# A change to a kernel

A Trainium2 kernel in Tile. Each change is traced through the code before it is run; then its result is given, and at the end why.

## The inputs

From the reference program:

~~~python
kernel_name = 'mk_conv_preact_d1_conv_nchw32_a35970'
def setup_inputs(seed: int = 0):
    np.random.seed(seed)
    _w = jnp.asarray
    def _rec_inputs():
        import jax
        import jax.numpy as jnp
        _gk = jax.random.key(seed)
        x = -0.0002928 + 1 * jax.random.normal(jax.random.fold_in(_gk, 1), (8, 32, 128, 128), jnp.float32)
        return x
    x = _rec_inputs()
    def _L0_conv_setup():
        import jax, jax.numpy as jnp
        import numpy as np
        key = jax.random.key(seed)
        k1, k2, k3 = jax.random.split(key, 3)
        x = jax.random.normal(k1, (8, 32, 128, 128), dtype=jnp.float32)
        weight = jax.random.normal(k2, (32, 32, 3, 3), dtype=jnp.float32)
        bias = jax.random.normal(k3, (32,), dtype=jnp.float32)
        return {'x': x, 'weight': weight, 'bias': bias, 'stride': 1, 'padding': 1}
    _L0_conv_all = _L0_conv_setup()
    _L0_conv_in = {k: v for k, v in _L0_conv_all.items() if k in ('weight', 'bias', )}
    del _L0_conv_all
    return {
        "x": x,
        "L0_conv_weight": _L0_conv_in["weight"],
        "L0_conv_bias": _L0_conv_in["bias"],
    }
~~~

## The kernel

This version passes the check below.

~~~python
import concourse.bass as bass
from concourse import mybir
F32 = mybir.dt.float32
AF = mybir.ActivationFunctionType
ALU = mybir.AluOpType
P = 128
EPS = 1e-5
FFT = 256
STATS = 8
BANK = 512
NSIGN = 8
LANDED = 16
class Queues:
    def __init__(self, nc):
        self.nc = nc
        self.names = {"pe": nc.tensor, "dve": nc.vector, "act": nc.scalar, "pool": nc.gpsimd, "sp": nc.sync}
        self.sems = {}
        self.done = {}
        self.seen = {name: {} for name in self.names}
        for name in self.names:
            if name != "sp":
                self.sems[name] = nc.alloc_semaphore(f"done_{name}")
                self.done[name] = 0
    def semaphore(self, name):
        self.sems[name] = self.nc.alloc_semaphore(name)
        self.done[name] = 0
    def _learn(self, name, token):
        for of, value in token.items():
            self.seen[name][of] = max(self.seen[name].get(of, 0), value)
    def __call__(self, name, emit, *needs, mark=False, adds=None):
        engine, seen = self.names[name], self.seen[name]
        waits = {}
        for token, of in needs:
            if seen.get(of, 0) < token[of]:
                waits[of] = max(waits.get(of, 0), token[of])
        for token, of in needs:
            self._learn(name, token)
        waits = list(waits.items())
        for of, value in waits[:-1]:
            engine.wait_ge(self.sems[of], value)
        op = emit(engine)
        if waits:
            of, value = waits[-1]
            op.wait_op(self.sems[of], value, "sem-ge")
        if adds is not None:
            of, by = adds, LANDED
        elif mark:
            of, by = name, 1
        else:
            return None
        op.then_inc(self.sems[of], by)
        self.done[of] += by
        return {**seen, of: self.done[of]}, of
def conv_preact_kernel(nc: bass.Bass, x: bass.AP, wb: bass.AP, out: bass.AP):
    NPAIR, _, _, H, W = x.shape
    B = 2 * NPAIR
    C = P // 4
    LO = (FFT - 2 * H) // 4 - 1
    N = H - LO
    ROWS = 11
    NCHUNK = N // ROWS
    NSTAT = H // STATS
    def sbuf(name, *shape):
        return nc.alloc_sbuf_tensor(name, list(shape), F32).ap()
    def psum(name, *shape):
        return nc.alloc_psum_tensor(name, list(shape), F32).ap()
    put = Queues(nc)
    pairs = [sbuf(f"x{pair}", P, 2, H, W) for pair in range(NPAIR)]
    xts = [pairs[img // 2][:, img % 2] for img in range(B)]
    wb_sb = sbuf("wb_sb", C, 9 * C + 4 * (1 + NSIGN))
    loaded = {}
    def load(to, of):
        name = f"load{len(put.sems)}"
        put.semaphore(name)
        return put("sp", lambda sp: sp.dma_start(to, of), adds=name)
    for img in range(2):
        loaded[img] = []
        for half in range(2):
            rows = slice(half * H // 2, (half + 1) * H // 2)
            loaded[img].append((rows.stop, load(xts[img][:, rows, :], x[0, :, img, rows, :])))
            if img == 0 and half == 0:
                weights_in = load(wb_sb, wb)
    for img in range(2):
        loaded[2 + img] = [(H, load(xts[2 + img], x[1, :, img]))]
    for pair in range(2, NPAIR):
        loaded[2 * pair] = loaded[2 * pair + 1] = [(H, load(pairs[pair], x[pair]))]
    def rows_in(img, last):
        return [token for k, (_, token) in enumerate(loaded[img]) if k == 0 or loaded[img][k - 1][0] < last]
    pair = sbuf("pair", P, P // 2, 2)
    w_sb = sbuf("w_sb", P, 4 * P)
    eps = sbuf("eps", P, 1)
    avg = sbuf("avg", P, P)
    warm = sbuf("warm", P, 1)
    pair_ok = put("pool", lambda e: e.memset(pair, 0.125), mark=True)
    for step, base in ((-1, 0), (1, 1)):
        pair_ok = put(
            "pool",
            lambda e: e.affine_select(
                out=pair, in_=pair, pattern=[[2 * step, P // 2], [0, 2]], base=base,
                channel_multiplier=-step, compare_op=ALU.is_ge, fill=0.0,
            ),
            pair_ok, mark=True,
        )
    w_zero = put("pool", lambda e: e.memset(w_sb, 0.0), mark=True)
    eps_ok = put("dve", lambda e: e.memset(eps, EPS * FFT * FFT), mark=True)
    pair2 = pair.rearrange("p a b -> p (a b)")
    sums = put(
        "dve", lambda e: e.tensor_add(avg[:, 0 : 2 * C], pair2[:, 0 : 2 * C], pair2[:, 2 * C : 4 * C]),
        pair_ok, mark=True,
    )
    sums = put(
        "dve", lambda e: e.tensor_add(avg[:, 2 * C : 3 * C], avg[:, 0:C], avg[:, C : 2 * C]), sums, mark=True
    )
    for k in (0, 1, 3):
        avg_ok = put(
            "dve", lambda e: e.tensor_copy(avg[:, k * C : (k + 1) * C], avg[:, 2 * C : 3 * C]), sums, mark=True
        )
    put("act", lambda e: e.activation(warm, eps, AF.Sqrt), eps_ok)
    bs_sb = sbuf("bs_sb", P, 1 + NSIGN)
    bias_sb, signs = bs_sb[:, 0:1], bs_sb[:, 1:]
    taps = wb_sb[:, 0 : 9 * C].rearrange("p (a b o) -> p a b o", a=3, b=3)
    w6 = w_sb.rearrange("p (dr dc r q o) -> p dr dc r q o", dr=2, dc=2, r=2, q=2)
    places = {
        0: ((0, slice(0, 1), slice(2, 3)), (1, slice(0, 2), slice(0, 2))),
        1: ((0, slice(0, 2), slice(1, 3)), (1, slice(1, 2), slice(0, 1))),
    }
    def spread(to, of):
        return put("act", lambda e: e.activation(to, of, AF.Identity), weights_in, w_zero, mark=True)
    for q in range(4):
        rin, cin = q // 2, q % 2
        to = slice(q * C, (q + 1) * C)
        of = 9 * C + q * (1 + NSIGN)
        bias_ok = spread(bs_sb[to, :], wb_sb[:, of : of + 1 + NSIGN])
        for dr, r, a in places[rin]:
            for dc, c, b in places[cin]:
                w_ok = spread(w6[to, dr, dc, r, c, :], taps[:, a, b, :])
    gs = [sbuf(f"g{k}", P, N, N) for k in range(2)]
    stats = [sbuf(f"stats{img}", P, NSTAT, 6) for img in range(B)]
    mvs = [sbuf(f"mv{k}", P, 2) for k in range(B)]
    terms = [sbuf(f"terms{k}", P, NSIGN + 1) for k in range(B)]
    squares = [sbuf(f"square{k}", P, NSIGN - 1) for k in range(B)]
    variances = [sbuf(f"var{k}", P, 2) for k in range(B)]
    stds = [sbuf(f"std{k}", P, 1) for k in range(B)]
    rstds = [sbuf(f"rstd{k}", P, 2) for k in range(B)]
    pss = [psum(f"ps{k}", P, NCHUNK, BANK) for k in range(2)]
    ps_ms = psum("ps_m", P, BANK)
    ps_w = psum("ps_w", P, BANK)
    stats_ok, terms_ok, group_ok, means_read, normal, conv_ok, biased, added = {}, {}, {}, {}, {}, {}, {}, {}
    warm_ok = None
    def take_stats(img):
        for s in range(NSTAT):
            stats_ok[img] = put(
                "dve",
                lambda e: e.bn_stats(
                    stats[img][:, s, :],
                    xts[img][:, STATS * s : STATS * (s + 1), :].rearrange("p h w -> p (h w)"),
                ),
                *rows_in(img, STATS * (s + 1)), mark=s == NSTAT - 1,
            )
    def aggregate(img):
        mv, t = mvs[img], terms[img]
        mv_ok = put(
            "dve", lambda e: e.bn_aggr(mv, stats[img].rearrange("p n s -> p (n s)")), stats_ok[img], mark=True
        )
        put("act", lambda e: e.activation(t[:, 0:NSIGN], signs, AF.Identity, scale=mv[:, 0:1]), mv_ok, bias_ok)
        terms_ok[img] = put(
            "act",
            lambda e: e.activation(t[:, NSIGN:], mv[:, 1:2], AF.Identity, bias=eps, scale=float(FFT * FFT)),
            mark=True,
        )
    def group(img):
        group_ok[img] = put(
            "pe",
            lambda e: e.matmul(ps_ms[:, 0 : NSIGN + 1], avg, terms[img], start=True, stop=True),
            terms_ok[img], avg_ok, *means_read.get(img - 1, ()), mark=True,
        )
    def normalize(img):
        xt, g, var, std, rstd = xts[img], gs[img % 2], variances[img], stds[img], rstds[img]
        square_ok = put(
            "act",
            lambda e: e.activation(squares[img], ps_ms[:, 1:NSIGN], AF.Square, accum_out=var[:, 0:1]),
            group_ok[img], mark=True,
        )
        copied = put(
            "dve", lambda e: e.tensor_copy(var[:, 1:2], ps_ms[:, NSIGN : NSIGN + 1]), square_ok, mark=True
        )
        std_ok = put(
            "act", lambda e: e.activation(std, var[:, 0:1], AF.Sqrt, bias=var[:, 1:2]), square_ok, copied, mark=True
        )
        rstd_ok = put("dve", lambda e: e.reciprocal(rstd[:, 0:1], std), std_ok, mark=True)
        shift_ok = put(
            "act",
            lambda e: e.activation(rstd[:, 1:2], ps_ms[:, 0:1], AF.Identity, scale=rstd[:, 0:1]),
            rstd_ok, mark=True,
        )
        means_read[img] = (copied, shift_ok)
        normal[img] = []
        for rows in (slice(0, ROWS + 1), slice(ROWS + 1, N)):
            normal[img].append(
                put(
                    "act",
                    lambda e: e.activation(
                        g[:, rows, :], xt[:, LO + rows.start : LO + rows.stop, LO:W], AF.Identity,
                        bias=rstd[:, 1:2], scale=rstd[:, 0:1],
                    ),
                    shift_ok, *rows_in(img, H), *conv_ok.get(img - 2, ()), mark=True,
                )
            )
    def add_bias(img):
        xt = xts[img]
        low = xt[:, N:H, :].rearrange("p h w -> p (h w)")
        right = xt[:, 0:N, N:W]
        free = [*normal[img]] + ([warm_ok] if img == 0 else [])
        biased[img] = [
            put("act", lambda e: e.activation(part, part, AF.Identity, bias=bias_sb), *free, mark=True)
            for part in (low, right)
        ]
    def multiply(img, n):
        g = gs[img % 2]
        ps = pss[img % 2][:, n, 0 : ROWS * N].rearrange("p (r w) -> p r w", w=N)
        for k in range(4):
            dr, dc = k // 2, k % 2
            rows = min(ROWS, N - dr - n * ROWS)
            top = n * ROWS + dr
            needs = [w_ok, normal[img][min(n, 1)]] + added.get(img - 2, [])
            ok = put(
                "pe",
                lambda e: e.matmul(
                    ps[:, 0:rows, 0 : N - dc], w_sb[:, k * P : (k + 1) * P],
                    g[:, top : top + rows, dc:N],
                    start=(k == 0), stop=(k == 3),
                ),
                *needs, mark=k == 3,
            )
        conv_ok[img] = [ok]
    def add(img, first, last):
        part = xts[img][:, first * ROWS : last * ROWS, 0:N].rearrange("p (n r) w -> p n r w", r=ROWS)
        ps = pss[img % 2][:, first:last, 0 : ROWS * N].rearrange("p n (r w) -> p n r w", w=N)
        ok = put(
            "dve",
            lambda e: e.scalar_tensor_tensor(part, in0=ps, scalar=bias_sb, in1=part, op0=ALU.add, op1=ALU.add),
            *conv_ok[img], bias_ok, mark=True,
        )
        added.setdefault(img, []).append(ok)
    put.semaphore("stored")
    def store(to, of, *needs):
        return put("sp", lambda sp: sp.dma_start(to, of), *needs, adds="stored")
    def finished(*imgs):
        return [token for img in imgs for token in (*biased[img], *added[img])]
    def keep_warm(first, times):
        piece = xts[0][:, first : first + STATS, :].rearrange("p h w -> p (h w)")
        for _ in range(times):
            ok = put(
                "pe", lambda e: e.matmul(ps_w, avg, piece, start=True, stop=True),
                avg_ok, *rows_in(0, H), mark=True,
            )
        return ok
    keep_warm(H // 2, 2)
    take_stats(0)
    aggregate(0)
    group(0)
    warm_ok = keep_warm(0, 1)
    normalize(0)
    add_bias(0)
    take_stats(1)
    for img in range(B):
        more = img + 1 < B
        multiply(img, 0)
        multiply(img, 1)
        if more:
            aggregate(img + 1)
        if img:
            add(img - 1, 0, NCHUNK)
            if img == 2 or img == 4:
                store(out[img // 2 - 1], pairs[img // 2 - 1], *finished(img - 2, img - 1))
            elif img > 4:
                store(out[(img - 1) // 2, :, (img - 1) % 2], xts[img - 1], *finished(img - 1))
        if more:
            group(img + 1)
            normalize(img + 1)
            add_bias(img + 1)
        multiply(img, 2)
        if img + 2 < B:
            take_stats(img + 2)
    xt, to = xts[B - 1], out[NPAIR - 1, :, 1]
    store(to[:, N:H, :], xt[:, N:H, :], biased[B - 1][0])
    add(B - 1, 0, 2)
    add(B - 1, 2, NCHUNK)
    stored = store(to[:, 0:N, :], xt[:, 0:N, :], biased[B - 1][1], *added[B - 1])
    seen = {**put.seen["sp"]}
    for of, value in stored[0].items():
        seen[of] = max(seen.get(of, 0), value)
    assert all(seen.get(of, 0) == done for of, done in put.done.items()), (seen, put.done)
    nc.sync.wait_ge(put.sems["stored"], put.done["stored"])
    numbers = sorted(sem.num for sem in put.sems.values())
    assert numbers == list(range(numbers[0], numbers[0] + len(numbers)))
    nc.sync.sem_clear(range(numbers[0], numbers[-1] + 1))
def kernel(x, L0_conv_weight, L0_conv_bias):
    import numpy as np
    import concourse.bacc as bacc
    from concourse.bass_utils import run_bass_kernel_spmd
    x = np.asarray(x)
    B, C, H, W = x.shape
    weight = np.asarray(L0_conv_weight)
    bits = [(-1.0) ** (np.arange(4 * C) // k % 2) for k in (2 * C, C, 1)]
    signs = -np.ones((4 * C, NSIGN), x.dtype)
    for k in range(1, NSIGN):
        signs[:, k] = FFT * np.prod([b for j, b in enumerate(bits) if k >> j & 1], axis=0)
    arrays = {
        "x_dram": np.ascontiguousarray(
            x.reshape(B // 2, 2, C, H // 2, 2, W // 2, 2).transpose(0, 4, 6, 2, 1, 3, 5)
        ).reshape(B // 2, 4 * C, 2, H // 2, W // 2),
        "wb_dram": np.concatenate(
            [
                weight.transpose(1, 2, 3, 0).reshape(C, 9 * C),
                np.concatenate(
                    [np.broadcast_to(np.asarray(L0_conv_bias).reshape(C, 1), (4, C, 1)),
                     signs.reshape(4, C, NSIGN)],
                    axis=2,
                ).transpose(1, 0, 2).reshape(C, 4 * (1 + NSIGN)),
            ],
            axis=1,
        ),
    }
    nc = bacc.Bacc("TRN2", target_bir_lowering=False, num_devices=1)
    args = [
        nc.dram_tensor(name, a.shape, mybir.dt.from_np(a.dtype), kind="ExternalInput").ap()
        for name, a in arrays.items()
    ]
    shape = arrays["x_dram"].shape
    args.append(nc.dram_tensor("out_dram", shape, F32, kind="ExternalOutput").ap())
    conv_preact_kernel(nc, *args)
    r = run_bass_kernel_spmd(nc, [arrays], core_ids=[0])
    out = np.asarray(r.results[0]["out_dram"]).reshape(B // 2, 2, 2, C, 2, H // 2, W // 2)
    return np.ascontiguousarray(out.transpose(0, 4, 3, 5, 1, 6, 2)).reshape(B, C, H, W)
~~~

## The check

Each version is built for the chip and then run in the instruction-level simulator with its race detector on. The run must end, and the outputs must be finite and agree with the reference within bounds. A version can fail by a data race, a semaphore race, a deadlock, NaN or inf, wrong values, a read of memory that it has not written, or a refusal by the build. The simulator fills memory that was never written with NaN and refuses most reads of bytes that still belong to an earlier tile. Tile gives a tile its slot at its first write; tiles of one tag take their slots in the order in which the code first writes them, while other ready work may be reordered; a deadlock over slots is found when the kernel is built. The race detector takes semaphore waits and drains, with what follows from them, as order. Queue order serves between TensorE's matmuls and transposes, except in the row-tile case below; on another engine it does not order a compute instruction's write after an earlier compute instruction's read, whatever the distance. It also counts as data races, when nothing orders them, two engines on one PSUM bank and 32-partition quadrant, reads included; two matmuls from different row tiles of one tiling mode into one bank and quadrant; and two Pool instructions in which different Q7 cores both read or both write the same 16 partitions, the cores being counted from each operand's start partition. A wait on an engine's compute instruction covers its earlier compute instructions. Most reads of SBUF or PSUM bytes last written under another tensor's name are refused, padding included.

## Change 1, to the kernel above

~~~diff
--- before.py
+++ after.py
@@ -6,9 +6,8 @@
 P = 128
 EPS = 1e-5
 FFT = 256
-STATS = 8
+FILL = 8
 BANK = 512
-NSIGN = 8
 LANDED = 16
 class Queues:
     def __init__(self, nc):
@@ -17,6 +16,7 @@
         self.sems = {}
         self.done = {}
         self.seen = {name: {} for name in self.names}
+        self.kept = None
         for name in self.names:
             if name != "sp":
                 self.sems[name] = nc.alloc_semaphore(f"done_{name}")
@@ -29,6 +29,14 @@
             self.seen[name][of] = max(self.seen[name].get(of, 0), value)
     def __call__(self, name, emit, *needs, mark=False, adds=None):
         engine, seen = self.names[name], self.seen[name]
+        if name == "pe" and self.kept is not None:
+            self.kept.append((emit, [(of, token[of]) for token, of in needs if seen.get(of, 0) < token[of]], mark))
+            for token, of in needs:
+                self._learn(name, token)
+            if not mark:
+                return None
+            self.done[name] += 1
+            return {**seen, name: self.done[name]}, name
         waits = {}
         for token, of in needs:
             if seen.get(of, 0) < token[of]:
@@ -51,6 +59,45 @@
         op.then_inc(self.sems[of], by)
         self.done[of] += by
         return {**seen, of: self.done[of]}, of
+    def emit_loop(self, times, steps):
+        kept, self.kept = self.kept, None
+        size = len(kept) // times
+        assert size * times == len(kept)
+        rounds = [kept[k * size : (k + 1) * size] for k in range(times)]
+        seen, plan = {}, []
+        for place in range(size):
+            waits = {}
+            for k in range(times):
+                assert rounds[k][place][2] == rounds[0][place][2]
+                for of, value in rounds[k][place][1]:
+                    value -= k * steps[of]
+                    if value > seen.get(of, 0):
+                        seen[of] = waits[of] = value
+            plan.append(waits)
+        for waits in plan:
+            for of, value in waits.items():
+                assert 0 < value and value + (times - 1) * steps[of] <= self.done[of], (of, value)
+        engine = self.names["pe"]
+        values, at = {}, {}
+        for of in steps:
+            first = next(plan[place][of] for place in range(size) if of in plan[place])
+            values[of] = engine.alloc_register(f"value_{of}")
+            at[of] = first
+            engine.reg_mov(values[of], at[of])
+        begin = dict(at)
+        with engine.Fori(0, times):
+            for place in range(size):
+                emit, _, mark = rounds[0][place]
+                for of, value in plan[place].items():
+                    if value != at[of]:
+                        engine.reg_add(values[of], values[of], value - at[of])
+                        at[of] = value
+                    engine.wait_ge(self.sems[of], values[of])
+                op = emit(engine)
+                if mark:
+                    op.then_inc(self.sems["pe"], 1)
+            for of in steps:
+                engine.reg_add(values[of], values[of], begin[of] + steps[of] - at[of])
 def conv_preact_kernel(nc: bass.Bass, x: bass.AP, wb: bass.AP, out: bass.AP):
     NPAIR, _, _, H, W = x.shape
     B = 2 * NPAIR
@@ -59,7 +106,6 @@
     N = H - LO
     ROWS = 11
     NCHUNK = N // ROWS
-    NSTAT = H // STATS
     def sbuf(name, *shape):
         return nc.alloc_sbuf_tensor(name, list(shape), F32).ap()
     def psum(name, *shape):
@@ -67,7 +113,7 @@
     put = Queues(nc)
     pairs = [sbuf(f"x{pair}", P, 2, H, W) for pair in range(NPAIR)]
     xts = [pairs[img // 2][:, img % 2] for img in range(B)]
-    wb_sb = sbuf("wb_sb", C, 9 * C + 4 * (1 + NSIGN))
+    wb_sb = sbuf("wb_sb", C, 2, 9 * C)
     loaded = {}
     def load(to, of):
         name = f"load{len(put.sems)}"
@@ -79,19 +125,23 @@
             rows = slice(half * H // 2, (half + 1) * H // 2)
             loaded[img].append((rows.stop, load(xts[img][:, rows, :], x[0, :, img, rows, :])))
             if img == 0 and half == 0:
-                weights_in = load(wb_sb, wb)
+                weights_in = load(wb_sb[:, :, 0 : 6 * C + 1], wb)
     for img in range(2):
         loaded[2 + img] = [(H, load(xts[2 + img], x[1, :, img]))]
     for pair in range(2, NPAIR):
         loaded[2 * pair] = loaded[2 * pair + 1] = [(H, load(pairs[pair], x[pair]))]
     def rows_in(img, last):
         return [token for k, (_, token) in enumerate(loaded[img]) if k == 0 or loaded[img][k - 1][0] < last]
+    NUMBERS = 8 * H * W
     pair = sbuf("pair", P, P // 2, 2)
     w_sb = sbuf("w_sb", P, 4 * P)
     eps = sbuf("eps", P, 1)
     avg = sbuf("avg", P, P)
     warm = sbuf("warm", P, 1)
-    pair_ok = put("pool", lambda e: e.memset(pair, 0.125), mark=True)
+    bias_sb = sbuf("bias_sb", P, 1)
+    pilots = [sbuf(f"pilot{k}", P, 1) for k in range(2)]
+    eps_ok = put("pool", lambda e: e.memset(eps, EPS * FFT * FFT), mark=True)
+    pair_ok = put("pool", lambda e: e.memset(pair, 1.0 / NUMBERS), mark=True)
     for step, base in ((-1, 0), (1, 1)):
         pair_ok = put(
             "pool",
@@ -101,101 +151,114 @@
             ),
             pair_ok, mark=True,
         )
-    w_zero = put("pool", lambda e: e.memset(w_sb, 0.0), mark=True)
-    eps_ok = put("dve", lambda e: e.memset(eps, EPS * FFT * FFT), mark=True)
     pair2 = pair.rearrange("p a b -> p (a b)")
     sums = put(
-        "dve", lambda e: e.tensor_add(avg[:, 0 : 2 * C], pair2[:, 0 : 2 * C], pair2[:, 2 * C : 4 * C]),
+        "pool", lambda e: e.tensor_add(avg[:, 0 : 2 * C], pair2[:, 0 : 2 * C], pair2[:, 2 * C : 4 * C]),
         pair_ok, mark=True,
     )
     sums = put(
-        "dve", lambda e: e.tensor_add(avg[:, 2 * C : 3 * C], avg[:, 0:C], avg[:, C : 2 * C]), sums, mark=True
+        "pool", lambda e: e.tensor_add(avg[:, 2 * C : 3 * C], avg[:, 0:C], avg[:, C : 2 * C]), sums, mark=True
     )
     for k in (0, 1, 3):
         avg_ok = put(
-            "dve", lambda e: e.tensor_copy(avg[:, k * C : (k + 1) * C], avg[:, 2 * C : 3 * C]), sums, mark=True
-        )
+            "pool", lambda e: e.tensor_copy(avg[:, k * C : (k + 1) * C], avg[:, 2 * C : 3 * C]), sums, mark=True
+        )
+    none_ok = put("pool", lambda e: e.memset(wb_sb[:, 0, 6 * C + 1 :], 0.0), mark=True)
     put("act", lambda e: e.activation(warm, eps, AF.Sqrt), eps_ok)
-    bs_sb = sbuf("bs_sb", P, 1 + NSIGN)
-    bias_sb, signs = bs_sb[:, 0:1], bs_sb[:, 1:]
-    taps = wb_sb[:, 0 : 9 * C].rearrange("p (a b o) -> p a b o", a=3, b=3)
-    w6 = w_sb.rearrange("p (dr dc r q o) -> p dr dc r q o", dr=2, dc=2, r=2, q=2)
-    places = {
-        0: ((0, slice(0, 1), slice(2, 3)), (1, slice(0, 2), slice(0, 2))),
-        1: ((0, slice(0, 2), slice(1, 3)), (1, slice(1, 2), slice(0, 1))),
-    }
-    def spread(to, of):
-        return put("act", lambda e: e.activation(to, of, AF.Identity), weights_in, w_zero, mark=True)
-    for q in range(4):
-        rin, cin = q // 2, q % 2
-        to = slice(q * C, (q + 1) * C)
-        of = 9 * C + q * (1 + NSIGN)
-        bias_ok = spread(bs_sb[to, :], wb_sb[:, of : of + 1 + NSIGN])
-        for dr, r, a in places[rin]:
-            for dc, c, b in places[cin]:
-                w_ok = spread(w6[to, dr, dc, r, c, :], taps[:, a, b, :])
     gs = [sbuf(f"g{k}", P, N, N) for k in range(2)]
-    stats = [sbuf(f"stats{img}", P, NSTAT, 6) for img in range(B)]
-    mvs = [sbuf(f"mv{k}", P, 2) for k in range(B)]
-    terms = [sbuf(f"terms{k}", P, NSIGN + 1) for k in range(B)]
-    squares = [sbuf(f"square{k}", P, NSIGN - 1) for k in range(B)]
-    variances = [sbuf(f"var{k}", P, 2) for k in range(B)]
-    stds = [sbuf(f"std{k}", P, 1) for k in range(B)]
-    rstds = [sbuf(f"rstd{k}", P, 2) for k in range(B)]
+    sums = [sbuf(f"sums{k}", P, 2, 2) for k in range(2)]
+    unused = sbuf("unused", P, H * W)
+    origins = [sbuf(f"origin{img}", P, 1) for img in range(B)]
+    squares = [sbuf(f"square{img}", P, 1) for img in range(B)]
+    variances = [sbuf(f"var{img}", P, 1) for img in range(B)]
+    stds = [sbuf(f"std{img}", P, 1) for img in range(B)]
+    rstds = [sbuf(f"rstd{img}", P, 2) for img in range(B)]
     pss = [psum(f"ps{k}", P, NCHUNK, BANK) for k in range(2)]
     ps_ms = psum("ps_m", P, BANK)
     ps_w = psum("ps_w", P, BANK)
-    stats_ok, terms_ok, group_ok, means_read, normal, conv_ok, biased, added = {}, {}, {}, {}, {}, {}, {}, {}
-    warm_ok = None
-    def take_stats(img):
-        for s in range(NSTAT):
-            stats_ok[img] = put(
-                "dve",
-                lambda e: e.bn_stats(
-                    stats[img][:, s, :],
-                    xts[img][:, STATS * s : STATS * (s + 1), :].rearrange("p h w -> p (h w)"),
-                ),
-                *rows_in(img, STATS * (s + 1)), mark=s == NSTAT - 1,
-            )
-    def aggregate(img):
-        mv, t = mvs[img], terms[img]
-        mv_ok = put(
-            "dve", lambda e: e.bn_aggr(mv, stats[img].rearrange("p n s -> p (n s)")), stats_ok[img], mark=True
-        )
-        put("act", lambda e: e.activation(t[:, 0:NSIGN], signs, AF.Identity, scale=mv[:, 0:1]), mv_ok, bias_ok)
-        terms_ok[img] = put(
+    first_ok, pilot_ok, origin_ok, sums_ok, group_ok, means_read = {}, {}, {}, {}, {}, {}
+    normal, conv_ok, biased, added = {}, {}, {}, {}
+    def take_first(img):
+        first_ok[img] = put(
+            "pool", lambda e: e.tensor_copy(pilots[img % 2], xts[img][:, 0, 0:1]),
+            *rows_in(img, 1), *([pilot_ok[img - 2]] if img > 1 else []), mark=True,
+        )
+    def pilot(img):
+        pilot_ok[img] = put(
+            "pe", lambda e: e.matmul(ps_w[:, 0:1], avg, pilots[img % 2], start=True, stop=True),
+            first_ok[img], avg_ok, *([origin_ok[img - 1]] if img else []), mark=True,
+        )
+    def parts(img):
+        return [slice(0, H // 2), slice(H // 2, H)] if img == 0 else [slice(0, H)]
+    def sum_up(img):
+        sums_ok.setdefault(img, [])
+        for k, rows in enumerate(parts(img)):
+            piece = xts[img][:, rows, :].rearrange("p h w -> p (h w)")
+            sums_ok[img].append(
+                put(
+                    "dve",
+                    lambda e: e.tensor_reduce(sums[img % 2][:, k, 0:1], piece, mybir.AxisListType.X, ALU.add),
+                    *rows_in(img, rows.stop), *([group_ok[img - 2]] if img > 1 else []), mark=True,
+                )
+            )
+    def pilot_back(img):
+        origin_ok[img] = put(
             "act",
-            lambda e: e.activation(t[:, NSIGN:], mv[:, 1:2], AF.Identity, bias=eps, scale=float(FFT * FFT)),
-            mark=True,
-        )
+            lambda e: e.activation(origins[img], ps_w[:, 0:1], AF.Identity, scale=-float(NUMBERS // 8)),
+            pilot_ok[img], mark=True,
+        )
+    def sum_squares(img):
+        sums_ok.setdefault(img, [])
+        for k, rows in enumerate(parts(img)):
+            piece = xts[img][:, rows, :].rearrange("p h w -> p (h w)")
+            sums_ok[img].append(
+                put(
+                    "act",
+                    lambda e: e.activation(
+                        unused[:, rows.start * W : rows.stop * W], piece, AF.Square, bias=origins[img],
+                        accum_out=sums[img % 2][:, k, 1:2],
+                    ),
+                    origin_ok[img], *rows_in(img, rows.stop), *([group_ok[img - 2]] if img > 1 else []), mark=True,
+                )
+            )
     def group(img):
-        group_ok[img] = put(
-            "pe",
-            lambda e: e.matmul(ps_ms[:, 0 : NSIGN + 1], avg, terms[img], start=True, stop=True),
-            terms_ok[img], avg_ok, *means_read.get(img - 1, ()), mark=True,
-        )
-    def normalize(img):
-        xt, g, var, std, rstd = xts[img], gs[img % 2], variances[img], stds[img], rstds[img]
+        last = len(parts(img)) - 1
+        for k in range(last + 1):
+            group_ok[img] = put(
+                "pe",
+                lambda e, k=k: e.matmul(ps_ms[:, 0:2], avg, sums[img % 2][:, k, :], start=(k == 0), stop=(k == last)),
+                *sums_ok[img], avg_ok, *means_read.get(img - 1, ()), mark=k == last,
+            )
+    def take_std(img, between=lambda: None):
         square_ok = put(
             "act",
-            lambda e: e.activation(squares[img], ps_ms[:, 1:NSIGN], AF.Square, accum_out=var[:, 0:1]),
-            group_ok[img], mark=True,
-        )
-        copied = put(
-            "dve", lambda e: e.tensor_copy(var[:, 1:2], ps_ms[:, NSIGN : NSIGN + 1]), square_ok, mark=True
-        )
+            lambda e: e.activation(squares[img], ps_ms[:, 0:1], AF.Square, bias=origins[img]),
+            group_ok[img], origin_ok[img], mark=True,
+        )
+        var_ok = put(
+            "dve",
+            lambda e: e.tensor_scalar(variances[img], ps_ms[:, 1:2], squares[img], None, op0=ALU.subtract),
+            square_ok, mark=True,
+        )
+        between()
         std_ok = put(
-            "act", lambda e: e.activation(std, var[:, 0:1], AF.Sqrt, bias=var[:, 1:2]), square_ok, copied, mark=True
-        )
-        rstd_ok = put("dve", lambda e: e.reciprocal(rstd[:, 0:1], std), std_ok, mark=True)
+            "act",
+            lambda e: e.activation(stds[img], variances[img], AF.Sqrt, bias=eps, scale=float(FFT * FFT)),
+            var_ok, mark=True,
+        )
+        rstd_ok = put("dve", lambda e: e.reciprocal(rstds[img][:, 0:1], stds[img]), std_ok, mark=True)
         shift_ok = put(
-            "act",
-            lambda e: e.activation(rstd[:, 1:2], ps_ms[:, 0:1], AF.Identity, scale=rstd[:, 0:1]),
+            "dve",
+            lambda e: e.tensor_scalar(
+                rstds[img][:, 1:2], ps_ms[:, 0:1], rstds[img][:, 0:1], -1.0, op0=ALU.mult, op1=ALU.mult
+            ),
             rstd_ok, mark=True,
         )
-        means_read[img] = (copied, shift_ok)
+        means_read[img] = (shift_ok,)
+    def normalize(img):
+        xt, g, rstd = xts[img], gs[img % 2], rstds[img]
         normal[img] = []
-        for rows in (slice(0, ROWS + 1), slice(ROWS + 1, N)):
+        for rows in (slice(0, ROWS + 1), slice(ROWS + 1, N)) if img == 0 else (slice(0, N),):
             normal[img].append(
                 put(
                     "act",
@@ -203,16 +266,16 @@
                         g[:, rows, :], xt[:, LO + rows.start : LO + rows.stop, LO:W], AF.Identity,
                         bias=rstd[:, 1:2], scale=rstd[:, 0:1],
                     ),
-                    shift_ok, *rows_in(img, H), *conv_ok.get(img - 2, ()), mark=True,
+                    *means_read[img], *rows_in(img, H), *conv_ok.get(img - 2, ()), mark=True,
                 )
             )
     def add_bias(img):
         xt = xts[img]
         low = xt[:, N:H, :].rearrange("p h w -> p (h w)")
         right = xt[:, 0:N, N:W]
-        free = [*normal[img]] + ([warm_ok] if img == 0 else [])
+        free = [*normal[img], *sums_ok[img], bias_ok] + ([warm_ok] if img == 0 else [])
         biased[img] = [
-            put("act", lambda e: e.activation(part, part, AF.Identity, bias=bias_sb), *free, mark=True)
+            put("pool", lambda e: e.tensor_scalar(part, part, bias_sb, None, op0=ALU.add), *free, mark=True)
             for part in (low, right)
         ]
     def multiply(img, n):
@@ -222,10 +285,10 @@
             dr, dc = k // 2, k % 2
             rows = min(ROWS, N - dr - n * ROWS)
             top = n * ROWS + dr
-            needs = [w_ok, normal[img][min(n, 1)]] + added.get(img - 2, [])
+            needs = [normal[img][min(n, len(normal[img]) - 1)]] + added.get(img - 2, [])
             ok = put(
                 "pe",
-                lambda e: e.matmul(
+                lambda e, k=k, dc=dc, rows=rows, top=top: e.matmul(
                     ps[:, 0:rows, 0 : N - dc], w_sb[:, k * P : (k + 1) * P],
                     g[:, top : top + rows, dc:N],
                     start=(k == 0), stop=(k == 3),
@@ -247,41 +310,75 @@
         return put("sp", lambda sp: sp.dma_start(to, of), *needs, adds="stored")
     def finished(*imgs):
         return [token for img in imgs for token in (*biased[img], *added[img])]
-    def keep_warm(first, times):
-        piece = xts[0][:, first : first + STATS, :].rearrange("p h w -> p (h w)")
+    def keep_warm(first, times, *needs):
+        piece = xts[0][:, first : first + FILL, :].rearrange("p h w -> p (h w)")
         for _ in range(times):
             ok = put(
                 "pe", lambda e: e.matmul(ps_w, avg, piece, start=True, stop=True),
-                avg_ok, *rows_in(0, H), mark=True,
+                *rows_in(0, H), *needs, mark=True,
             )
         return ok
-    keep_warm(H // 2, 2)
-    take_stats(0)
-    aggregate(0)
+    take_first(0)
+    pilot(0)
+    pilot_back(0)
+    keep_warm(H // 2, 2, origin_ok[0])
+    sum_up(0)
+    sum_squares(0)
+    taps = wb_sb.rearrange("p t k -> p (t k)")[:, 0 : 15 * C].rearrange("p (a b o) -> p a b o", a=5, b=3)
+    w5 = w_sb.rearrange("p (dr dc r k) -> p dr dc r k", dr=2, dc=2, r=2)
+    places = {
+        0: ((0, slice(0, 1), slice(2, 3)), (1, slice(0, 2), slice(0, 2))),
+        1: ((0, slice(0, 2), slice(1, 3)), (1, slice(1, 2), slice(0, 1))),
+    }
+    w_zero = put("pool", lambda e: e.memset(w_sb, 0.0), mark=True)
+    for q in range(4):
+        rin, cin = q // 2, q % 2
+        to = slice(q * C, (q + 1) * C)
+        bias_ok = put("pool", lambda e: e.tensor_copy(bias_sb[to, :], wb_sb[:, 1, 6 * C : 6 * C + 1]), weights_in, mark=True)
+        for dc, c, b in places[cin]:
+            w_ok = put(
+                "pool",
+                lambda e: e.tensor_copy(
+                    w5[to, :, dc, :, c.start * C : c.stop * C],
+                    taps[:, 1 - rin : 5 - rin, b, :].rearrange("p (dr r) b o -> p dr r (b o)", dr=2),
+                ),
+                w_zero, none_ok, weights_in, mark=True,
+            )
+    take_first(1)
     group(0)
-    warm_ok = keep_warm(0, 1)
+    warm_ok = keep_warm(0, 1, w_ok)
+    pilot(1)
+    take_std(0)
     normalize(0)
     add_bias(0)
-    take_stats(1)
+    pilot_back(1)
+    sum_squares(1)
+    sum_up(1)
+    put.kept = []
     for img in range(B):
         more = img + 1 < B
+        if img + 2 == B:
+            put.emit_loop(NPAIR - 1, {"act": 2 * 5, "dve": 2 * 5, "pool": 2 * 3})
         multiply(img, 0)
         multiply(img, 1)
-        if more:
-            aggregate(img + 1)
         if img:
             add(img - 1, 0, NCHUNK)
             if img == 2 or img == 4:
                 store(out[img // 2 - 1], pairs[img // 2 - 1], *finished(img - 2, img - 1))
             elif img > 4:
                 store(out[(img - 1) // 2, :, (img - 1) % 2], xts[img - 1], *finished(img - 1))
+        if img + 2 < B:
+            take_first(img + 2)
+            pilot(img + 2)
         if more:
             group(img + 1)
+            take_std(img + 1, (lambda: pilot_back(img + 2)) if img + 2 < B else (lambda: None))
             normalize(img + 1)
             add_bias(img + 1)
         multiply(img, 2)
         if img + 2 < B:
-            take_stats(img + 2)
+            sum_squares(img + 2)
+            sum_up(img + 2)
     xt, to = xts[B - 1], out[NPAIR - 1, :, 1]
     store(to[:, N:H, :], xt[:, N:H, :], biased[B - 1][0])
     add(B - 1, 0, 2)
@@ -302,24 +399,16 @@
     x = np.asarray(x)
     B, C, H, W = x.shape
     weight = np.asarray(L0_conv_weight)
-    bits = [(-1.0) ** (np.arange(4 * C) // k % 2) for k in (2 * C, C, 1)]
-    signs = -np.ones((4 * C, NSIGN), x.dtype)
-    for k in range(1, NSIGN):
-        signs[:, k] = FFT * np.prod([b for j, b in enumerate(bits) if k >> j & 1], axis=0)
     arrays = {
         "x_dram": np.ascontiguousarray(
             x.reshape(B // 2, 2, C, H // 2, 2, W // 2, 2).transpose(0, 4, 6, 2, 1, 3, 5)
         ).reshape(B // 2, 4 * C, 2, H // 2, W // 2),
         "wb_dram": np.concatenate(
             [
-                weight.transpose(1, 2, 3, 0).reshape(C, 9 * C),
-                np.concatenate(
-                    [np.broadcast_to(np.asarray(L0_conv_bias).reshape(C, 1), (4, C, 1)),
-                     signs.reshape(4, C, NSIGN)],
-                    axis=2,
-                ).transpose(1, 0, 2).reshape(C, 4 * (1 + NSIGN)),
+                weight.transpose(1, 2, 3, 0)[:, [1, 2, 0, 1]].reshape(C, 2, 6 * C),
+                np.stack([np.zeros_like(np.asarray(L0_conv_bias)), np.asarray(L0_conv_bias)], axis=1).reshape(C, 2, 1),
             ],
-            axis=1,
+            axis=2,
         ),
     }
     nc = bacc.Bacc("TRN2", target_bir_lowering=False, num_devices=1)
~~~

### Trace

1. Hunks in order.
- Constants: `STATS` becomes `FILL`; `NSIGN` goes.
- `Queues.kept` and `emit_loop`: PE instructions are recorded, then emitted in a `Fori` with register waits on the act, dve and pool semaphores.
- `wb_sb` becomes [32, 2, 288]; the load fills `[:, :, 0:193]`.
- Setup moves to Pool: `eps`, `pair`, `avg`, `none_ok`; new `bias_sb`, `pilots`.
- Statistics: `take_first`, `pilot` (ps_w), `sum_up`, `pilot_back`, `sum_squares`, `group` (ps_ms), `take_std`; new `sums`, `unused`, `origins`.
- `normalize` is one piece for img > 0; `add_bias` moves to Pool; `multiply` drops `w_ok`.
- The weight spread moves to Pool `tensor_copy` through `taps` and `w5`.
- Main loop reordered; `emit_loop(3, act 10, dve 10, pool 6)` at img 6.
- Host: new `wb_dram` layout.

2. Sizes: H = W = 64, C = 32, LO = 31, N = 33, NCHUNK = 3, B = 8. SBUF per partition: `pairs` 128 KiB, `unused` 16 KiB, `gs` 8712 B, the rest about 6 KiB, near 159 KiB of about 208. PSUM keeps 3+3+1+1 = 8 banks. Space fits.

3. Is `taps` fully written? Flat columns 0..191 hold weight rows 1, 2; column 192 is the host zero; 193..287 come from `memset(wb_sb[:, 0, 6 * C + 1 :], 0.0)`; 288..479 hold rows 0, 1; the bias sits at 480. So a = 0..4 reads w1, w2, 0, w0, w1. For rin = 0, `1 - rin : 5 - rin` gives (dr0,r0)=w2, (dr0,r1)=0, (dr1,r0)=w0, (dr1,r1)=w1, as old `places[0]`. For rin = 1: w1, w2, 0, w0, as old `places[1]`. The values agree.

4. Is the view `"p (dr r) b o -> p dr r (b o)"` expressible? b steps 32, o steps 1 over 32, so they merge; three free dims remain. No shape fault here.

5. Pool accesses across partitions. The `avg` build uses all 128 partitions from partition 0 on every operand and is chained by `pair_ok` and `sums`; the three copies write disjoint columns with the same cores. The spread is different:
`tensor_copy(bias_sb[to, :], wb_sb[:, 1, 6 * C : 6 * C + 1])`, needs `weights_in` only;
`tensor_copy(w5[to, ...], taps[...])`, needs `w_zero, none_ok, weights_in`.
The input starts at partition 0 and the output at 32q. Is a Pool copy between partition ranges legal? The Trainium skill, "GPSIMD Engine Reference", says core k owns partitions 16k..16k+15 for ordinary compute; on whether the build refuses such a copy, the Trainium skill does not say. A refusal stays an open possibility.

6. Ordering of those copies by the check's rule, which counts cores from each operand's start partition. Pool counts: eps 1, pair 2..4, adds 5, 6, copies 7..9, `none_ok` 10, `take_first(0)` 11, `w_zero` 12. Then q = 0: bias 13, weights 14 (waits pool ≥ 12), 15. q = 1: bias 16, weights 17, 18, no waits, since `seen` already covers every need. Reads: always partitions 0..31 from start 0, cores 0 and 1 each time. Writes: q = 1 writes partitions 32..47 by core 0 and 48..63 by core 1 counted from start 32; q = 2 writes 64..95. Among instructions 13..24, each 16-partition block is written by the same core number. Against `w_zero` (core 2 on 32..47) the wait on 12 orders `w5` copies. So far no conflict among the copies.

7. Step 6 omits one pair, since the rule speaks of the same 16 partitions. Instruction 16 writes `bias_sb[32:64]` by cores 0, 1; `w_zero` wrote partitions 32..63 by cores 2, 3, but instruction 14 already waited for pool ≥ 12, which precedes 16 in the queue. Instruction 13 has no such wait, yet uses cores 0, 1 on partitions 0..31 as `w_zero` does. Afterwards `take_first(1)` (25) writes `pilots[1]` on all 128 partitions, core 2 on 32..47, and needs only `rows_in(1, 1)`. Nothing waits for instructions 16..24, in which core 0 wrote partitions 32..47, 64..79 and 96..111. Different cores both write the same 16 partitions, unordered. The bytes differ (`pilots[1]` against `w_sb`), and the rule as stated names partitions only. The same skill page warns that consecutive Pool instructions are no barrier between cores. This matches a data race as the check defines it.

8. PSUM ps_w. `pilot_back(0)` waits `pilot_ok[0]`; `keep_warm(..., origin_ok[0])` waits the read. `pilot(img)` waits `origin_ok[img - 1]`, and `pilot_back` waits `pilot_ok`. The bank alternates cleanly. `keep_warm(0, 1, w_ok)` also orders PE after the weights.

9. PSUM ps_ms. `group` waits `means_read[img - 1]` (DVE `shift_ok`), which follows `square_ok` through `var_ok`. ACT Square, then DVE subtract (`square_ok`), then DVE shift: no two engines overlap.

10. `unused`: ACT writes it for each image. `sum_squares(img)` waits `origin_ok[img]`, a later ACT instruction than `sum_squares(img - 1)`, and that wait covers earlier ones. Ordered.

11. In-place writes of `xts`. `add_bias` waits `normal`, `sums_ok`, `bias_ok`. The DVE `add` follows `conv_ok`, behind `normal`, which on ACT follows `sum_squares`. `take_first` is covered through `pilot`. Sound.

12. Arithmetic. `avg` = 1/32768 over 8 partitions, so `origins` = −(group mean of first elements), common to the group. ps_ms holds the mean and E[(x+o)²]; subtracting (mean+o)² gives the variance. The origin has spread about 0.35, so little cancels.

13. The loop. Kept entries per image: 8 + pilot + group + 4 = 14; six images give size 28. Counts per image: ACT 5 (square, pilot_back, std, normal, sum_squares), pool 3, DVE 5, but image 0 has no `add` and makes 4. The plan takes the largest shifted value. Before the loop ACT = 10, DVE = 6. DVE: img 0 ends at 10, img 1 at 15, img 2 at 20. `group(1)` needs 6; `group(3)` needs `sum_up(3)` = 15, shifted 5; so round 1 waits 16, which is `add(1)`, needing `multiply(1, 2)` of round 0. Met. `multiply(2, 0)` needs `add(0)` = 11, shifted 1, and waits 11 in round 1. `group(2)` needs 10, then 20, 30. `multiply(3, 0)` needs `add(1)` = 16, shifted 6, covered by the wait for 16. ACT and pool are periodic. No deadlock.

14. Is the lagging `add(img - 1)` sound with `conv_ok`? It reads after `multiply(img - 1, 2)`, and `multiply(img + 1, 0)` waits it. Unchanged.

15. Weighing. PSUM, values and the loop close. The new risk is the Pool spread. A build refusal of the shifted Pool copy would come first, but no printed rule establishes it. Step 7 gives an unordered pair on every schedule: `take_first(1)` against the shifted copies, with differing cores on the same partitions. If the detector demands overlapping bytes, the version could pass. The forecast is a data race.

Verdict before the run: it fails with a data race (chance of passing: 35 in 100).

### Result

The version failed with a data race.

~~~text
RaceCondition: Serialization hazard (Pool instruction with Q7 core 0 writing SBUF partitions 32-47 then Pool instruction with Q7 core 2 writing SBUF partitions 32-47): the earlier instruction is Pool instruction #23 and engine Pool is only synchronized with Pool instructions through #17 when the current instruction issues; two Q7 cores both reading, or both writing, the same 16 SBUF partitions at the same time can corrupt data and hang the Pool engine (seen on trn2 hardware). Make the Pool engine wait for the earlier instruction's completion before it issues the current one.
Earlier instruction:
I-85 :  PL TensorCopy out=[dt.float32@w_sb_set+16544:[[512, 32], [256, 2], [64, 2], [1, 32]]] in=[dt.float32@wb_sb_set+96:[[576, 32], [96, 4], [1, 32]]]  update:S[done_pool]++1
Current instruction:
I-92 :  PL TensorCopy wait:S[load7]>=16 out=[dt.float32@pilot1_set:[[1, 128], [1, 1]]] in=[dt.float32@x0_set+4096:[[8192, 128], [1, 1]]]  update:S[done_pool]++1
~~~

## Trying a fix

Step 7 found this fault. The earlier instruction, #23 or `I-85`, is the first `w5` copy for q = 1. The current one, `I-92`, is `take_first(1)`, writing `pilot1`. Synchronization reaches only #17, so Pool needs a wait on the last spread copy, `w_ok`, before that write.

~~~diff
--- before.py
+++ after.py
@@ -182,5 +182,5 @@
         first_ok[img] = put(
             "pool", lambda e: e.tensor_copy(pilots[img % 2], xts[img][:, 0, 0:1]),
-            *rows_in(img, 1), *([pilot_ok[img - 2]] if img > 1 else []), mark=True,
+            *rows_in(img, 1), *([pilot_ok[img - 2]] if img > 1 else []), *([w_ok] if img == 1 else []), mark=True,
         )
     def pilot(img):
~~~

`take_first(1)` now waits for Pool count 24, which covers all shifted copies from 13 on. Later Pool instructions follow that wait and start at partition 0. `w_ok` is assigned before this call, and no copy needs anything later, so no deadlock arises and no count or space changes. The remaining risk is a hidden fault in the `Fori` loop's register waits; the recount of the DVE waits, 6, 16 and 26 for the odd images' `group`, closes. Chance of passing: 84 in 100.

The patched version passed the check.

The run confirms that the added wait closes the race; the patched version was not run on a chip. The order is a real one and cures the fault, giving up only the overlap of `take_first(1)` with the last copies. "the first `w5` copy for q = 1" is false: column offset 160 is dc = 1, the second one. "all shifted copies from 13 on" is also false: 13..15 start at partition 0, and the shifted ones are 16..24.

## Why change 1 failed

The deciding rule comes from the check and the message: two Q7 cores may not both read, or both write, the same 16 partitions unordered, even in different tensors, and cores are counted from each operand's start partition. The copy that the message names is the second weight copy of q = 1, value 18. The earlier kernel ran the spread on ACT, so no Pool instruction there wrote from a shifted start.

The message says that two cores doing this at the same time can corrupt data and hang Pool, as seen on trn2 hardware. The Trainium skill, "GPSIMD Engine Reference", agrees that consecutive Pool instructions are no barrier between cores.

The trace in hindsight. The trace's forecast was right. Step 7 decided it, and its Pool counts fit the message. Its "Nothing waits for instructions 16..24" holds only for Pool before 25: PE waits for 24 in `keep_warm(0, 1, w_ok)`. Step 13's "Before the loop ACT = 10" is false: `pilot_back` 2, `sum_squares` 3, `take_std` 2, `normalize` 2 make 9. Its claim that ACT and pool are periodic holds for their increments per image and for PE's needs of pool, but not for PE's needs of ACT: `multiply(0, 0)` needs 6, while `multiply(2, 0)` needs 18, shifted 8. Round 0 therefore waits for 8, `pilot_back(1)`, which is issued before the loop, so no deadlock follows. Step 1 is wrong that `pair` moves to Pool, since the earlier kernel already built it there, and `none_ok` is new. Step 5's fixed map of core k to partitions 16k..16k+15 is false for the shifted copies: that map is only the case of start 0. The failing run settles two doubts: the build accepts the shifted Pool copy (step 5), and the detector needs no overlapping bytes (step 15). The patched version's pass shows that the race hid no second fault that the check finds.

To carry over. For two Pool instructions, count the Q7 cores from each operand's start partition. Where different cores both read, or both write, the same 16 partitions, check that a wait or an explicit drain, or what follows from them, orders the later instruction after the completion of the earlier one, even when the tensors differ.
